# Relational graph layers with edge normalisation, layer norm and log-softmax

A Trainium2 kernel in raw Bass, and a series of changes to it. Each change is traced through the code, then its result is given.

`stage_layer` takes 6656 tiles of 128 edges through a ring of 13 blocks of 64 tiles: SP loads indices, Pool gathers message rows by indirect DMA, and DVE scales each landed block by the factors in `env.big0`. DVE builds one-hot matrices in `hot`, PE multiplies them with the rows into two PSUM accumulators in `sums`, and DVE adds those to `acc`, eight steps to a group. The semaphores `landed`, `scaled`, `hot_ready`, `multiplied` and `added` order that chain, and `free` returns ring blocks to Pool. In the first layer `Norm` computes the edge factors beforehand by scans along the edge list, and PE and ACT turn them into `env.big0`. Other stages build the step and index tables, form the message tables, and finish with log-softmax, a residual and layer norm.

## The inputs

The reference program's inputs, by name, type and shape:

~~~text
x: float32 [50000, 16]
src: int32 [850000]
dst: int32 [850000]
edge_type_6: int32 [850000]
edge_type_8: int32 [850000]
L0_gnn_W: float32 [5, 8, 8]
L0_gnn_Bv: float32 [5, 8]
L1_gnn_W1: float32 [8, 16, 16]
L1_gnn_root1: float32 [16, 16]
L1_gnn_b1: float32 [16]
L1_gnn_W2: float32 [8, 16, 16]
L1_gnn_root2: float32 [16, 16]
L1_gnn_b2: float32 [16]
~~~

## The kernel

This version passes the check below. Parts that the changes do not touch are left out, as marked.

~~~python
import concourse.bass as bass
from concourse import mybir
from contextlib import ExitStack
F32 = mybir.dt.float32
BF16 = mybir.dt.bfloat16
U16 = mybir.dt.uint16
I16 = mybir.dt.int16
I32 = mybir.dt.int32
ALU = mybir.AluOpType
ACT = mybir.ActivationFunctionType
AX = mybir.AxisListType
P = 128
FEAT = 16
NODES1 = 50000
EDGES = 850000
CH = 8
NODES0 = NODES1 // CH
ROW0 = CH * FEAT
TYPES0 = 5
RELS = 8
EPS = 1e-5
TILES = 6656
LISTS = P
PER = TILES // LISTS
COLS = PER * P
LAST_VALID = EDGES - (LISTS - 1) * COLS
FULL_TILES = EDGES // P
WINS = -(-NODES1 // P)
STEPS = 7040
SPAN = 64
SPANS = STEPS // SPAN
GROUP = 8
GROUPS = STEPS // GROUP
RING = 13
RTILES = RING * SPAN
TURNS = TILES // RTILES
HOLD = -(-(WINS - 1 + SPAN - 1) // SPAN)
ACC_WINS = 400
# ... lines 39 to 44 left out
PER_ROUND = 8
TILE_ROUNDS = BLOCKS0 // PER_ROUND
ROUNDS = -(-(FULL_TILES + WINS0) // (SPAN0 * PER_ROUND))
GATES = 220
PARTS = 4
TPW = 7
SETS = WINS0 // TPW
CHUNK = TPW * CH
# ... lines 53 to 55 left out
class Steps:
    def __init__(self, eng, sem, done=0):
        self.eng, self.sem, self.n, self.done = eng, sem, 0, done
    def __call__(self, ins):
        ins.then_inc(self.sem, 1)
        self.n += 1
    def wait(self):
        self.eng.wait_ge(self.sem, self.done + self.n)
class Scope:
    def __init__(self, nc, ctx, prefix):
        self.nc, self.ctx, self.prefix = nc, ctx, prefix
        self.sems = []
        ctx.callback(self.clear)
# ... lines 69 to 72 left out
    def sb(self, name, shape, dt=F32):
        return self.ctx.enter_context(self.nc.sbuf_tensor(f"{self.prefix}_{name}", shape, dt))
    def ps(self, name, shape):
        return self.ctx.enter_context(self.nc.psum_tensor(f"{self.prefix}_{name}", shape, F32))
    def sem(self, name):
        self.sems.append(self.nc.alloc_semaphore(name=f"{self.prefix}_{name}"))
        return self.sems[-1]
    def block(self):
        return self.ctx.enter_context(self.nc.Block())
def fetch(pool, out, table, idx, count, landed):
    for j in range(count):
        pool.indirect_dma_start(out=out[:, j, :], out_offset=None, in_=table,
                                in_offset=bass.IndirectOffsetOnAxis(ap=idx[:, j:j + 1], axis=0)).then_inc(landed, 16)
def load_x(eng, env, x_sb, landed):
    eng.dma_start(x_sb[:, 0:WINS0 - 1, :], env.x[0:(WINS0 - 1) * P * CH, :]
                  .rearrange("(t n o) b -> n t (o b)", n=P, o=CH)).then_inc(landed, 16)
    eng.dma_start(x_sb[0:TAIL0, WINS0 - 1, :], env.x[(WINS0 - 1) * P * CH:NODES1, :]
                  .rearrange("(n o) b -> n (o b)", o=CH)).then_inc(landed, 16)
LIST_PARTS = ((0, 112), (112, 127))
def load_list(eng, to, frm, landed):
    for a, z in LIST_PARTS:
        eng.dma_start(to[a:z, :], frm[a * COLS:z * COLS].rearrange("(p c) -> p c", c=COLS)).then_inc(landed, 16)
    eng.dma_start(to[LISTS - 1:LISTS, 0:LAST_VALID],
                  frm[(LISTS - 1) * COLS:EDGES].rearrange("(p c) -> p c", p=1)).then_inc(landed, 16)
def stage_edges(nc, env):
    width = TYPES0 * ROW0
    with ExitStack() as ctx:
# ... lines 100 to 127 left out
        slot0_i = s.sb("slot0_i", [P, SPAN], I32)
        step_v = s.sb("step_v", [P, SPAN], I16)
        step_v0 = s.sb("step_v0", [P, SPAN], I16)
        first_w = s.sb("first_w", [P, SPAN // GROUP], I32)
        first_w0 = s.sb("first_w0", [P, SPAN // GROUP], I32)
        gate_w = s.sb("gate_w", [P, 2], I32)
        got = s.sb("got", [P, SPAN // PARTS, P], I32)
        pad = s.sb("pad", [16, (TILES * P - EDGES) // 16], I32)
        turn_ps = [s.ps(f"turn_ps{b}", [P, 512]) for b in range(2)]
        mul_ps = s.ps("mul_ps", [P, 2, 512])
        bend_ps = s.ps("bend_ps", [P, 512])
        wide_ps = [s.ps(f"wide_ps{b}", [P, 4, P]) for b in range(2)]
        small_in, x_in, last_in, src_in, type6_in, type8_in, dst_stored, padded, iotas = map(s.sem, (
# ... lines 141 to 155 left out
        def _(sp):
# ... lines 157 to 175 left out
            for t in range(WINS0):
                rows = TAIL0 if t == WINS0 - 1 else P
                sp.wait_ge(read_out, t + 1)
                sp.dma_start(table0[t * P:t * P + rows, :], out[0:rows, t % 2, :]).then_inc(stored[t % 2], 16)
            sp.wait_ge(tables_ready, 1)
            for to, frm in ((env.step_d, step_v), (env.step0_d, step_v0)):
                sp.dma_start(to.rearrange("(p j) -> p j", j=SPAN), frm[0:SPANS, :]).then_inc(tables_out, 16)
            for to, frm in ((env.first_d, first_w), (env.first0_d, first_w0)):
                sp.dma_start(to.rearrange("(p j) -> p j", j=SPAN // GROUP), frm[0:SPANS, :]).then_inc(tables_out, 16)
            sp.dma_start(env.gate_d.rearrange("(p j) -> p j", j=2), gate_w[0:SPANS, :]).then_inc(tables_out, 16)
            sp.wait_ge(tables_out, 80)
            for to, frm in ((env.steps, env.step_d), (env.steps0, env.step0_d), (env.firsts, env.first_d),
                            (env.firsts0, env.first0_d), (env.gate_w, env.gate_d)):
                sp.dma_start(to[:, :], frm.rearrange("(a k) -> a k", a=1)).then_inc(tables_back, 16)
            sp.wait_ge(wide_read, batches)
            sp.dma_start(env.idx0_d, typ6[:, :]).then_inc(idx_out, 16)
            sp.wait_ge(wide_read, 2 * batches)
            sp.dma_start(env.idx1_d, typ8[:, :]).then_inc(idx_out, 16)
            sp.wait_ge(idx_out, 32)
            sp.wait_ge(tables_back, 80)
            sp.wait_ge(dst_stored, 48)
            for b in range(2):
                sp.wait_ge(stored[b], 16 * ((WINS0 + 1 - b) // 2))
        @block.gpsimd
        def _(pool):
            nc.gpsimd.iota(win_id[:, :], pattern=[[1, WINS]], base=0, channel_multiplier=0,
                           allow_small_or_imprecise_dtypes=True).then_inc(iotas, 1)
            nc.gpsimd.iota(step_id[:, :], pattern=[[1, SPAN]], base=0, channel_multiplier=SPAN,
                           allow_small_or_imprecise_dtypes=True).then_inc(iotas, 1)
            nc.gpsimd.iota(env.lane_id[:, :], pattern=[[1, P]], base=0, channel_multiplier=0,
                           allow_small_or_imprecise_dtypes=True).then_inc(iotas, 1)
            nc.gpsimd.iota(env.rel_id[:, :], pattern=[[1, RELS]], base=0, channel_multiplier=0,
                           allow_small_or_imprecise_dtypes=True).then_inc(iotas, 1)
            pool.wait_ge(steps_ready, 1)
            pool.wait_ge(dst_stored, 48)
            rows = env.dst_d.rearrange("(t q) -> t q", q=P)
            for b in range(PARTS):
                if b:
                    pool.wait_ge(got_turned, b * part // 4)
                fetch(pool, got[0:SPANS], rows, step_i[0:SPANS, b * part:(b + 1) * part], part, got_in[b])
        @block.scalar
        def _(act):
            for i in range(CH):
                act.dma_start(rep[i * FEAT:(i + 1) * FEAT, :],
                              env.w0[i:i + 1, :].to_broadcast([FEAT, TYPES0 * CH])).then_inc(small_in, 16)
            act.dma_start(bias_in[:, :], env.b0.rearrange("(a t) o -> a (t o)", a=1)).then_inc(small_in, 16)
            act.dma_start(env.ident[:, :], env.eye).then_inc(small_in, 16)
            act.wait_ge(x_in, 32)
            def stage(t):
                if t > 1:
                    act.wait_ge(turned, t - 1)
                nc.scalar.copy(xt[:, t % 2, :], x_sb[:, t, :]).then_inc(staged, 1)
            stage(0)
            for t in range(WINS0):
                if t + 1 < WINS0:
                    stage(t + 1)
                act.wait_ge(turned, t + 1)
                if t > 1:
                    act.wait_ge(multiplied, t - 1)
                nc.scalar.copy(x_turned[:, t % 2, :], turn_ps[t % 2][:, 0:P]).then_inc(back, 1)
                act.wait_ge(multiplied, t + 1)
                if t > 1:
                    act.wait_ge(stored[t % 2], 16 * (t // 2))
                nc.scalar.copy(out[:, t % 2, 0:512], mul_ps[:, 0, :])
                nc.scalar.copy(out[:, t % 2, 512:width], mul_ps[:, 1, 0:width - 512]).then_inc(read_out, 1)
            def turned_lists(to, done):
                view = to[:, :].rearrange("q (p k) -> q k p", k=PER)
                for n in range(batches):
                    act.wait_ge(wide_turned, done + n + 1)
                    nc.scalar.copy(view[:, 4 * n:4 * n + 4, :], wide_ps[n % 2][:, :, :]).then_inc(wide_read, 1)
            act.wait_ge(idx0_ready, 1)
            turned_lists(typ6, 0)
            by_step = env.local[:, :].rearrange("e (p j) -> e j p", j=SPAN)
            for n in range(SPAN // 4):
                act.wait_ge(got_turned, n + 1)
                nc.scalar.copy(by_step[:, 4 * n:4 * n + 4, :], turn_ps[n % 2][:, :].rearrange(
                    "e (j p) -> e j p", j=4)[:, :, 0:SPANS]).then_inc(got_used, 1)
            act.wait_ge(idx1_ready, 1)
            turned_lists(typ8, batches)
        @block.tensor
        def _(pe):
# ... lines 257 to 260 left out
            pe.wait_ge(mix_ready, 1)
            def turn(t):
                pe.wait_ge(staged, t + 1)
                if t > 1:
                    pe.wait_ge(back, t - 1)
                nc.tensor.transpose(turn_ps[t % 2][:, 0:P], xt[:, t % 2, :], env.ident[:, :]).then_inc(turned, 1)
            turn(0)
            for t in range(WINS0):
# ... lines 269 to 273 left out
                for k, (a, z) in enumerate(((0, 512), (512, width))):
                    nc.tensor.matmul(mul_ps[:, k, 0:z - a], x_turned[:, t % 2, :], mix[:, a:z], start=True, stop=False)
                    last = nc.tensor.matmul(mul_ps[:, k, 0:z - a], one_row[:, :], bias_row[:, a:z],
                                            start=False, stop=True)
                last.then_inc(multiplied, 1)
            def turn_lists(ready, done):
                pe.wait_ge(ready, 1)
                for n in range(batches):
                    if done + n > 1:
                        pe.wait_ge(wide_read, done + n - 1)
                    for j in range(4):
                        k = 4 * n + j
                        last = nc.tensor.transpose(wide_ps[n % 2][:, j, :], flat[:, k * P:(k + 1) * P], env.ident[:, :])
                    last.then_inc(wide_turned, 1)
            turn_lists(idx0_ready, 0)
            pe.wait_ge(back, WINS0)
            for n in range(SPAN // 4):
# ... lines 291 to 294 left out
                for j in range(4):
                    k = (4 * n + j) % part
                    last = nc.tensor.transpose(turn_ps[n % 2][:, j * P:j * P + SPANS],
                                               got[0:SPANS, k, :].bitcast(F32), env.ident[0:SPANS, 0:SPANS])
                last.then_inc(got_turned, 1)
            turn_lists(idx1_ready, batches)
        @block.vector
        def _(dve):
# ... lines 303 to 362 left out
            st(nc.vector.tensor_scalar(turn_n[:, :], step_t[:, :], float(RTILES), None, ALU.is_ge))
            for k in range(2, TURNS):
                st.wait()
                st(nc.vector.scalar_tensor_tensor(turn_n[:, :], step_t[:, :], float(k * RTILES), turn_n[:, :],
                                                  ALU.is_ge, ALU.add))
            st(nc.vector.tensor_scalar(slot0_i[:, :], step_i[:, :], RTILES0 - 1, None, ALU.bitwise_and))
            st.wait()
            st(nc.vector.scalar_tensor_tensor(slot_f[:, :], turn_n[:, :], -float(RTILES), step_t[:, :],
                                              ALU.mult, ALU.add))
            st(nc.vector.scalar_tensor_tensor(step_v0[:, :], slot0_i[:, :], float(GROUP), step_c[:, :],
                                              ALU.mult, ALU.add))
            st.wait()
            st(nc.vector.scalar_tensor_tensor(step_v[:, :], slot_f[:, :], float(GROUP), step_c[:, :],
# ... lines 376 to 390 left out
            for b in range(PARTS):
# ... lines 392 to 397 left out
                dve.sem_inc(got_ready, 1)
            dve.wait_ge(wide_turned, batches)
            dve.wait_ge(type8_in, 48)
            st(nc.vector.scalar_tensor_tensor(flat[:, :], src[:, :], float(RELS), typ8[:, :], ALU.mult, ALU.add))
            st.wait()
            dve.sem_inc(idx1_ready, 1)
def stage_sum0(nc, env):
    with ExitStack() as ctx:
# ... lines 406 to 419 left out
            def load(k):
                return eng.value_load(gate[0:1, bass.ds(k, 1)])
# ... lines 422 to 429 left out
        def _(sp):
            def body(b, turn, k):
                sp.wait_ge(free, k + 1)
                sp.dma_start(idx[:, b, :], env.idx0_d[:, bass.ds(k * SPAN0, SPAN0)]).then_inc(idx_in[b], 16)
            each_block(sp, env.gate_t, NODES0, TILE_ROUNDS, body)
        @block.gpsimd
        def _(pool):
            pool.wait_ge(start, 1)
            def body(b, turn, k):
                pool.wait_ge(idx_in[b], (turn + 1) * 16)
                pool.sem_inc(claimed, 1)
                fetch(pool, rows[:, b * SPAN0:(b + 1) * SPAN0], env.table0, idx[:, b], SPAN0, landed[b])
            each_block(pool, env.gate_t, NODES0, TILE_ROUNDS, body)
        @block.tensor
        def _(pe):
            pe.wait_ge(start, 1)
            pe.sem_inc(free, 2)
            def body(b, turn, k):
                with pe.If(pe.value_load(env.gate_t[0:1, bass.ds(k, 1)]) < NODES0):
                    pe.wait_ge(landed[b], (turn + 1) * (16 * SPAN0))
                for g in range(per):
                    _, where = nc.values_load_multi_w_load_instructions(
                        env.steps0[0:1, bass.ds(k * SPAN0 + g * GROUP, GROUP)], engines=[pe.engine],
                        min_val=0, max_val=RTILES0 * GROUP - 1)
                    pe.wait_ge(hot_ready, k * per + g + 1)
                    pe.wait_ge(added, k * per + g + 1)
                    for c in range(2):
                        nc.tensor.matmul(ps[g % 2][:, c * 512:(c + 1) * 512], zero[:, 0:P], zero[:, :],
                                         start=True, stop=False, skip_group_check=True)
                    for j, v in enumerate(where):
                        last = nc.tensor.matmul(ps[g % 2][:, bass.ds((v % GROUP) * ROW0, ROW0)], hot[:, g % 2, j, :],
                                                rows[:, bass.ds(v // GROUP, 1), :].rearrange("e a f -> e (a f)"),
                                                start=False, stop=True, skip_group_check=True)
                    last.then_inc(multiplied, 1)
                pe.sem_inc(free, 1)
            each_block(pe, env.gate_w, WINS0, ROUNDS, body)
        @block.vector
        def _(dve):
            nc.vector.memset(zero[:, :], 0.0)
            nc.vector.memset(env.acc0[:, :, :], 0.0)
            nc.vector.tensor_copy(iota_ps[:, 0:P], env.lane_id[:, :])
            nc.vector.memset(rows[:, :, :], 0.0).then_inc(start, 1)
            dve.wait_ge(start, 1)
            dve.sem_inc(added, 2)
            def body(b, turn, k):
                def add(g):
                    first = dve.value_load(env.firsts0[0:1, bass.ds(k * per + g, 1)], min_val=0, max_val=WINS0)
                    at = env.acc0[:, bass.ds(first, GROUP), :]
                    dve.wait_ge(multiplied, k * per + g + 1)
                    dve.wait_ge(added, k * per + g + 2)
                    nc.vector.tensor_tensor(at, at, ps[g % 2][:, :].rearrange("n (w f) -> n w f", f=ROW0),
                                            ALU.add).then_inc(added, 1)
                for g in range(per):
                    if g > 1:
                        add(g - 2)
                    local = env.local[:, bass.ds(k * SPAN0 + g * GROUP, GROUP)]
                    nc.vector.tensor_tensor(hot[:, g % 2, :, :], iota_ps[:, 0:P].unsqueeze(1).to_broadcast(
                        [P, GROUP, P]), local.unsqueeze(2).to_broadcast([P, GROUP, P]), ALU.is_equal
                        ).then_inc(hot_ready, 1)
                add(per - 2)
                add(per - 1)
            each_block(dve, env.gate_w, WINS0, ROUNDS, body)
# ... lines 492 to 510 left out
class Table:
# ... lines 512 to 552 left out
        def turn(t):
            pe.wait_ge(self.staged, t + 1)
            if t > 1:
                pe.wait_ge(self.back, t - 1)
            nc.tensor.transpose(self.turn_ps[t % 2][:, 0:P], self.xt[:, t % 2, :],
                                self.env.ident[:, :]).then_inc(self.turned, 1)
# ... lines 559 to 570 left out
    def act(self, act):
        nc = self.nc
        act.wait_ge(self.values_ready, 1)
        def stage(t):
            if t > 1:
                act.wait_ge(self.turned, t - 1)
            nc.scalar.copy(self.xt[:, t % 2, :], self.values[:, t, :]).then_inc(self.staged, 1)
        def turn_back(t):
            act.wait_ge(self.turned, t + 1)
            if t > 1:
                act.wait_ge(self.multiplied, t - 1)
            nc.scalar.copy(self.x_turned[:, t % 2, :], self.turn_ps[t % 2][:, 0:P]).then_inc(self.back, 1)
        stage(0)
        stage(1)
        turn_back(0)
        for t in range(WINS0):
            if t + 1 < WINS0:
                turn_back(t + 1)
            if t + 2 < WINS0:
                stage(t + 2)
            act.wait_ge(self.multiplied, t + 1)
            if t > 1:
                act.wait_ge(self.stored[t % 2], (t // 2) * self.per_tile())
            nc.scalar.copy(self.out[:, t % 2, 0:512], self.mul_ps[t % 2][:, 0, :]).then_inc(self.read_out, 1)
    def dve(self, dve):
        nc = self.nc
        for t in range(WINS0):
            dve.wait_ge(self.multiplied, t + 1)
            if t > 1:
                dve.wait_ge(self.stored[t % 2], (t // 2) * self.per_tile())
# ... lines 601 to 603 left out
    def per_tile(self):
        return 16 if self.root_d is None else 32
    def sp(self, sp):
        for t in range(WINS0):
# ... lines 608 to 614 left out
            if self.root_d is not None:
                at = slice(t * P * CH, (t + 1) * P * CH)
                sp.dma_start(self.root_d[at, :].rearrange("(n o) c -> n (o c)", o=CH),
                             self.out[:, t % 2, self.width:]).then_inc(self.stored[t % 2], 16)
        for b in range(2):
            sp.wait_ge(self.stored[b], self.per_tile() * ((WINS0 + 1 - b) // 2))
# ... lines 621 to 632 left out
        def _(sp):
            sp.wait_ge(zeroed, 1)
            load_x(sp, env, x_sb, loaded)
            tb.load_weights(sp)
            sp.wait_ge(x1_ready, 1)
            sp.dma_start(env.x1_d.rearrange("(t n o) b -> n t (o b)", n=P, o=CH), x_sb[:, :, :]).then_inc(x1_stored, 16)
            tb.sp(sp)
            sp.wait_ge(x1_stored, 16)
        @block.scalar
        def _(act):
            act.wait_ge(var_ready, 1)
            nc.scalar.activation(var[:, :], var[:, :], ACT.Sqrt).then_inc(rooted, 1)
            tb.act(act)
        @block.tensor
        def _(pe):
            tb.pe(pe)
        @block.vector
        def _(dve):
            st = Steps(dve, step)
            nc.vector.memset(x_sb[:, WINS0 - 1, :], 0.0).then_inc(zeroed, 1)
            tb.make_mix(dve)
            dve.wait_ge(loaded, 32)
            layer0 = env.acc0[:, 0:WINS0, :]
            st(nc.vector.tensor_tensor(x_sb[:, :, :], x_sb[:, :, :], layer0, ALU.add))
            st.wait()
            def root():
                dve.sem_inc(var_ready, 1)
                dve.wait_ge(rooted, 1)
            layer_norm(nc, st, x_sb[:, :, :].rearrange("p t (o b) -> p (t o) b", b=FEAT),
                       layer0.rearrange("p t (o b) -> p (t o) b", b=FEAT), mean[:, :], var[:, :], slots, root)
            dve.sem_inc(x1_ready, 1)
            dve.sem_inc(tb.values_ready, 1)
            tb.dve(dve)
class Norm:
    def __init__(self, nc, env, s, ps):
        self.nc, self.env = nc, env
        s = Scope(nc, s.ctx, s.prefix + "n")
        self.count = env.big0
        self.norm = env.big1
        self.junk = env.big1[:, :].bitcast(BF16)[:, 0:COLS]
        both = env.big2[:, :].bitcast(BF16)
        self.in_first, self.in_last = both[:, 0:COLS], both[:, COLS:2 * COLS]
        self.mine = self.in_first
        self.rel = env.big3[:, :].bitcast(BF16)[:, 0:COLS]
        self.keep = env.big3[:, :].bitcast(BF16)[:, COLS:2 * COLS + 1]
        small = ps[:, 3584:4096]
        self.ends_ps = small[0:RELS, 0:2 * P].rearrange("r (j p) -> r j p", j=2)
        self.start_ps = small[:, 2 * P:2 * P + 2 * RELS].rearrange("p (j r) -> p j r", j=2)
        self.wide_ps = small[:, 0:2 * P].rearrange("p (j q) -> p j q", j=2)
        self.turn_ps = [ps[:, b * 512:(b + 1) * 512].rearrange("q (k p) -> q k p", k=4) for b in (5, 6)]
        self.before = s.sb("before", [P, 1], I32)
        self.after = s.sb("after", [P, 1], I32)
        self.flag = s.sb("flag", [P, 2])
        self.wide = s.sb("wide", [P, 2, P])
        self.cont_row = s.sb("cont_row", [P, P])
        self.pass_row = s.sb("pass_row", [P, P])
        self.back_row = s.sb("back_row", [P, P])
        self.ends = s.sb("ends", [P, 2, RELS])
        self.carry_in = s.sb("carry_in", [RELS, 2, P])
        self.carry_row = s.sb("carry_row", [RELS, 2, P])
        self.start_row = s.sb("start_row", [RELS, 2, P])
        self.start = s.sb("start", [P, 2, RELS])
        (self.padded, self.type_in, self.dst_in, self.summed, self.wide_ready, self.wide_turned, self.turned,
         self.rows_ready, self.returned, self.step, self.norm_ready, self.list_turned, self.list_read) = map(s.sem, (
             "padded", "type_in", "dst_in", "summed", "wide_ready", "wide_turned", "turned", "rows_ready", "returned",
             "nstep", "norm_ready", "list_turned", "list_read"))
        self.batches = PER // 4
    def sp(self, sp):
        env = self.env
        sp.wait_ge(self.padded, 1)
        sp.dma_start(self.count[:, :].bitcast(I32), env.dst_d.rearrange("(p c) -> p c", c=COLS)
                     ).then_inc(self.dst_in, 16)
        sp.dma_start(self.before[1:P, :], env.dst_d[0:(P - 1) * COLS].rearrange("(p c) -> p c", c=COLS)
                     [:, COLS - 1:COLS]).then_inc(self.dst_in, 16)
        sp.dma_start(self.after[0:P - 1, :], env.dst_d[COLS:P * COLS].rearrange("(p c) -> p c", c=COLS)
                     [:, 0:1]).then_inc(self.dst_in, 16)
        load_list(sp, self.norm[:, :].bitcast(I32), env.type8, self.type_in)
    def pe(self, pe):
        nc, ident = self.nc, self.env.ident
        pe.wait_ge(self.wide_ready, 1)
        for j in range(2):
            nc.tensor.transpose(self.wide_ps[:, j, :], self.wide[:, j, :], ident[:, :]).then_inc(self.wide_turned, 1)
        pe.wait_ge(self.summed, 1)
        for j in range(2):
            nc.tensor.transpose(self.ends_ps[:, j, :], self.ends[:, j, :], ident[:, :]).then_inc(self.turned, 1)
        pe.wait_ge(self.rows_ready, 1)
        for j in range(2):
            nc.tensor.transpose(self.start_ps[:, j, :], self.start_row[:, j, :],
                                ident[0:RELS, 0:RELS]).then_inc(self.returned, 1)
        pe.wait_ge(self.norm_ready, 1)
        for n in range(self.batches):
            if n > 1:
                pe.wait_ge(self.list_read, n - 1)
            for j in range(4):
                k = 4 * n + j
                last = nc.tensor.transpose(self.turn_ps[n % 2][:, j, :], self.norm[:, k * P:(k + 1) * P], ident[:, :])
            last.then_inc(self.list_turned, 1)
    def act(self, act):
        view = self.env.big0[:, :].rearrange("q (p k) -> q k p", k=PER)
        for n in range(self.batches):
            act.wait_ge(self.list_turned, n + 1)
            self.nc.scalar.copy(view[:, 4 * n:4 * n + 4, :], self.turn_ps[n % 2]).then_inc(self.list_read, 1)
    def dve(self, dve):
        nc, env = self.nc, self.env
        st = Steps(dve, self.step)
        nc.vector.memset(self.before[:, :], -1)
        nc.vector.memset(self.after[:, :], NODES1 + 1)
        nc.vector.memset(self.norm[:, :].bitcast(I32)[:, LAST_VALID:], 0).then_inc(self.padded, 1)
        dst = self.count[:, :].bitcast(I32)
        typ = self.norm[:, :].bitcast(I32)
        dve.wait_ge(self.dst_in, 48)
        st(nc.vector.tensor_tensor(self.keep[:, 1:COLS], dst[:, 1:COLS], dst[:, 0:COLS - 1], ALU.is_equal))
        st(nc.vector.memset(self.keep[:, 0:1], 1.0))
        st(nc.vector.tensor_tensor(self.keep[:, COLS:COLS + 1], dst[:, COLS - 1:COLS], self.after[:, :], ALU.is_equal))
        st(nc.vector.tensor_tensor(self.flag[:, 0:1], dst[:, 0:1], self.before[:, :], ALU.is_equal))
        st(nc.vector.tensor_tensor(self.flag[:, 1:2], dst[:, 0:1], dst[:, COLS - 1:COLS], ALU.is_equal))
        first = self.carry_col(st, dst, 0)
        last = self.carry_col(st, dst, 1)
        st(nc.vector.memset(self.carry_in[:, :, :], 0.0))
        st(nc.vector.memset(self.start_row[:, :, :], 0.0))
        st(nc.vector.memset(self.pass_row[:, :], 0.0))
# ... lines 754 to 793 left out
        st.wait()
        dve.sem_inc(self.rows_ready, 1)
        dve.wait_ge(self.returned, 2)
        st(nc.vector.tensor_copy(self.start[:, :, :], self.start_ps[:, :, :]))
        st.wait()
        count = self.count
        for r in range(RELS):
            st(nc.vector.tensor_scalar(self.mine, self.rel, float(r), None, ALU.is_equal))
            st.wait()
            st(nc.vector.tensor_tensor_scan(count[:, :], self.keep[:, 0:COLS], self.mine, self.start[:, 0, r:r + 1],
                                            ALU.mult, ALU.add))
            st.wait()
            st(nc.vector.tensor_tensor_scan(count[:, ::-1], self.keep[:, COLS:0:-1], count[:, ::-1],
                                            self.start[:, 1, r:r + 1], ALU.mult, ALU.max))
            st.wait()
            st(nc.vector.copy_predicated(self.norm[:, :], self.mine.bitcast(U16), count[:, :]))
            st.wait()
        st(nc.vector.tensor_scalar_max(self.norm[:, :], self.norm[:, :], 1.0))
        st.wait()
# ... lines 813 to 815 left out
    def carry_col(self, st, dst, j):
        col = self.start[:, j, 0:1]
        at = 0 if j == 0 else COLS - 1
        st(self.nc.vector.tensor_copy(col, dst[:, at:at + 1]))
        return col
def stage_layer(nc, env, name, table, bias, first_layer):
    with ExitStack() as ctx:
        s = Scope(nc, ctx, name)
        rows = s.sb("rows", [P, RTILES, FEAT])
        idx = s.sb("idx", [P, RING, SPAN], I32)
        hot = s.sb("hot", [P, 2, GROUP, P])
        zero = s.sb("zero", [1, P])
        bias_in = s.sb("bias_in", [P, FEAT])
        ps = s.ps("ps", [P, 8 * 512])
        free, claimed, started, hot_ready, multiplied, added, scale_ready, scaled, root_in, other_in, bias_added = map(
            s.sem, ("free", "claimed", "started", "hot_ready", "multiplied", "added", "scale_ready", "scaled",
                    "root_in", "other_in", "bias_added"))
        idx_in = [s.sem(f"idx_in{b}") for b in range(RING)]
        landed = [s.sem(f"landed{b}") for b in range(RING)]
        norm = Norm(nc, env, s, ps) if first_layer else None
        sums = [ps[:, b * 512:b * 512 + GROUP * FEAT] for b in range(2)]
        lane_ps = ps[:, 2 * 512:2 * 512 + P]
        scale_ps = ps[:, 3 * 512:3 * 512 + SPAN]
        acc, root = env.acc, env.root
        per = SPAN // GROUP
        by_node = lambda d: d.rearrange("(w n) f -> n w f", n=P)
        block = s.block()
        @block.sync
        def _(sp):
            for b in range(RING):
                sp.dma_start(idx[:, b, :], env.idx1_d[:, b * SPAN:(b + 1) * SPAN]).then_inc(idx_in[b], 16)
            if norm:
                norm.sp(sp)
            sp.dma_start(bias_in[:, :], bias.rearrange("(a c) -> a c", a=1).to_broadcast([P, FEAT])
                         ).then_inc(root_in, 16)
            sp.wait_ge(started, 1)
            if first_layer:
                sp.dma_start(root, by_node(env.root1_d)).then_inc(root_in, 16)
            else:
                sp.dma_start(env.x1, by_node(env.x1_d)).then_inc(other_in, 16)
            with sp.Fori(0, TURNS - 1) as i:
                for b in range(RING):
                    sp.wait_ge(landed[b], (i + 1) * (16 * SPAN))
                    sp.dma_start(idx[:, b, :], env.idx1_d[:, bass.ds((i + 1) * RTILES + b * SPAN, SPAN)]
                                 ).then_inc(idx_in[b], 16)
            if not first_layer:
                sp.wait_ge(other_in, 16)
        @block.gpsimd
        def _(pool):
            pool.sem_inc(free, RING)
            with pool.Fori(0, TURNS) as i:
                for b in range(RING):
                    pool.wait_ge(idx_in[b], (i + 1) * 16)
                    pool.wait_ge(free, i * RING + b + 1)
                    pool.sem_inc(claimed, 1)
                    fetch(pool, rows[:, b * SPAN:(b + 1) * SPAN], table, idx[:, b], SPAN, landed[b])
        if norm:
            @block.scalar
            def _(act):
                norm.act(act)
        @block.tensor
        def _(pe):
            if norm:
                norm.pe(pe)
            pe.wait_ge(started, 1)
            def span(m):
                for g in range(per):
                    _, where = nc.values_load_multi_w_load_instructions(
                        env.steps[0:1, bass.ds(m * SPAN + g * GROUP, GROUP)], engines=[pe.engine],
                        min_val=0, max_val=RTILES * GROUP - 1)
                    pe.wait_ge(hot_ready, m * per + g + 1)
                    pe.wait_ge(added, m * per + g + 1)
                    nc.tensor.matmul(sums[g % 2], zero[:, :], zero[:, :], start=True, stop=False,
                                     skip_group_check=True)
                    for j, v in enumerate(where):
                        last = nc.tensor.matmul(sums[g % 2][:, bass.ds((v % GROUP) * FEAT, FEAT)], hot[:, g % 2, j, :],
                                                rows[:, bass.ds(v // GROUP, 1), :].rearrange("e a f -> e (a f)"),
                                                start=False, stop=True, skip_group_check=True)
                    last.then_inc(multiplied, 1)
            with pe.Fori(0, HOLD) as m:
                pe.wait_ge(scaled, m + 1)
                span(m)
            with pe.Fori(HOLD, TURNS * RING) as m:
                pe.wait_ge(scaled, m + 1)
                span(m)
                pe.sem_inc(free, 1)
            with pe.Fori(TURNS * RING, SPANS) as m:
                span(m)
        @block.vector
        def _(dve):
            if norm:
                norm.dve(dve)
                dve.wait_ge(norm.list_read, norm.batches)
            nc.vector.memset(zero[:, :], 0.0)
            nc.vector.memset(acc[:, :, :], 0.0)
            nc.vector.tensor_copy(lane_ps, env.lane_id[:, :]).then_inc(started, 1)
            dve.wait_ge(started, 1)
            dve.sem_inc(added, 2)
            def span(m):
                def add(g):
                    first = dve.value_load(env.firsts[0:1, bass.ds(m * per + g, 1)], min_val=0, max_val=WINS - 1)
                    at = acc[:, bass.ds(first, GROUP), :]
                    dve.wait_ge(multiplied, m * per + g + 1)
                    dve.wait_ge(added, m * per + g + 2)
                    nc.vector.tensor_tensor(at, at, sums[g % 2].rearrange("n (w f) -> n w f", f=FEAT), ALU.add
                                            ).then_inc(added, 1)
                for g in range(per):
                    if g > 1:
                        add(g - 2)
                    local = env.local[:, bass.ds(m * SPAN + g * GROUP, GROUP)]
                    nc.vector.tensor_tensor(hot[:, g % 2, :, :], lane_ps.unsqueeze(1).to_broadcast([P, GROUP, P]),
                                            local.unsqueeze(2).to_broadcast([P, GROUP, P]), ALU.is_equal
                                            ).then_inc(hot_ready, 1)
                add(per - 2)
                add(per - 1)
            with dve.Fori(0, TURNS) as i:
                for b in range(RING):
                    m = i * RING + b
                    at = rows[:, b * SPAN:(b + 1) * SPAN, :]
                    nc.vector.tensor_copy(scale_ps, env.big0[:, bass.ds(m * SPAN, SPAN)]).then_inc(scale_ready, 1)
                    dve.wait_ge(scale_ready, m + 1)
                    dve.wait_ge(landed[b], (i + 1) * (16 * SPAN))
                    nc.vector.tensor_tensor(at, at, scale_ps.unsqueeze(2).to_broadcast([P, SPAN, FEAT]),
                                            ALU.mult).then_inc(scaled, 1)
                    span(m)
            with dve.Fori(TURNS * RING, SPANS) as m:
                span(m)
            dve.wait_ge(root_in, 32 if first_layer else 16)
            nc.vector.tensor_tensor(root, root, bias_in[:, :].unsqueeze(1).to_broadcast([P, CH * WINS0, FEAT]),
                                    ALU.add).then_inc(bias_added, 1)
            dve.wait_ge(bias_added, 1)
            dve.wait_ge(added, GROUPS + 2)
            nodes = acc[:, 0:CH * WINS0, :]
            nc.vector.tensor_tensor(nodes, nodes, root, ALU.add).then_inc(bias_added, 1)
            dve.wait_ge(bias_added, 2)
            if first_layer:
                nc.vector.tensor_scalar(nodes, nodes, 0.0, None, ALU.max).then_inc(bias_added, 1)
                dve.wait_ge(bias_added, 3)
def stage_middle(nc, env, weights, table):
    with ExitStack() as ctx:
# ... lines 956 to 961 left out
        def _(sp):
            tb.load_weights(sp)
            tb.sp(sp)
        @block.scalar
        def _(act):
            tb.act(act)
        @block.tensor
        def _(pe):
            tb.pe(pe)
        @block.vector
        def _(dve):
            tb.make_mix(dve)
            dve.sem_inc(tb.values_ready, 1)
            tb.dve(dve)
# ... lines 976 to 984 left out
        def _(sp):
            for c in range(TPW):
                sp.wait_ge(finished, c + 1)
                a, z = c * CHUNK, min((c + 1) * CHUNK, WINS - 1)
                sp.dma_start(env.out[a * P:z * P, :].rearrange("(w n) f -> n w f", n=P), env.acc[:, a:z, :]
                             ).then_inc(stored, 16)
            rest = NODES1 - (WINS - 1) * P
            sp.dma_start(env.out[(WINS - 1) * P:NODES1, :], env.acc[0:rest, WINS - 1, :]).then_inc(stored, 16)
            sp.wait_ge(stored, 16 * (TPW + 1))
        @block.scalar
        def _(act):
            for c in range(TPW):
                here = env.acc[:, c * CHUNK:(c + 1) * CHUNK, :]
                act.wait_ge(asked, c * 3 + 1)
                nc.scalar.activation(big[:, :, :], here, ACT.Exp).then_inc(answered, 1)
                act.wait_ge(asked, c * 3 + 2)
                nc.scalar.activation(stat1[:, :], stat1[:, :], ACT.Ln).then_inc(answered, 1)
                act.wait_ge(asked, c * 3 + 3)
                nc.scalar.activation(stat2[:, :], stat2[:, :], ACT.Sqrt).then_inc(answered, 1)
        @block.vector
        def _(dve):
            st = Steps(dve, step)
            stat = lambda v: v.unsqueeze(2).to_broadcast([P, CHUNK, FEAT])
            for c in range(TPW):
                here = env.acc[:, c * CHUNK:(c + 1) * CHUNK, :]
                x1 = env.x1[:, c * CHUNK:(c + 1) * CHUNK, :]
                def ask(n):
                    dve.sem_inc(asked, 1)
                    dve.wait_ge(answered, c * 3 + n)
                st(nc.vector.tensor_reduce(stat1[:, :], here, AX.X, ALU.max))
                st.wait()
                st(nc.vector.tensor_tensor(here, here, stat(stat1[:, :]), ALU.subtract))
                st.wait()
                ask(1)
                st(nc.vector.tensor_reduce(stat1[:, :], big[:, :, :], AX.X, ALU.add))
                st.wait()
                ask(2)
                st(nc.vector.tensor_tensor(here, here, stat(stat1[:, :]), ALU.subtract))
                st.wait()
                st(nc.vector.tensor_tensor(here, here, x1, ALU.add))
                st.wait()
                layer_norm(nc, st, here, big[:, :, :], stat1[:, :], stat2[:, :], CHUNK, lambda: ask(3))
                dve.sem_inc(finished, 1)
class Env:
    pass
def gnn_layers(nc, x, src, dst, type6, type8, w0, b0, w1, root1, bias1, w2, root2, bias2, eye, out):
# ... lines 1031 to 1033 left out
    dram = lambda name, shape, dt=F32: nc.dram_tensor(name, shape, dt, kind="Internal").ap()
    env.dst_d = dram("dst_d", (TILES * P,), I32)
    env.idx0_d = dram("idx0_d", (P, TILES), I32)
    env.idx1_d = dram("idx1_d", (P, TILES), I32)
    env.step_d = dram("step_d", (STEPS,), I16)
    env.step0_d = dram("step0_d", (STEPS,), I16)
    env.first_d = dram("first_d", (GROUPS,), I32)
    env.first0_d = dram("first0_d", (GROUPS,), I32)
    env.gate_d = dram("gate_d", (GATES,), I32)
    env.table0 = dram("table0", (NODES0 * TYPES0, ROW0))
    nodes = WINS0 * CH * P
    table1 = dram("table1", (NODES1 * RELS, FEAT))
    table2 = dram("table2", (nodes * RELS, FEAT))
    env.root1_d = dram("root1_d", (nodes, FEAT))
    env.x1_d = dram("x1_d", (nodes, FEAT))
    with ExitStack() as ctx:
        ctx.enter_context(nc.allow_non_contiguous_dma(reason="single columns of the edge list; nodes by window"))
        s = Scope(nc, ctx, "all")
        env.ident = s.sb("ident", [P, P])
        env.lane_id = s.sb("lane_id", [P, P])
        env.rel_id = s.sb("rel_id", [P, RELS])
        env.local = s.sb("local", [P, STEPS], BF16)
        env.steps = s.sb("steps", [1, STEPS], I16)
        env.firsts = s.sb("firsts", [1, GROUPS], I32)
        with ExitStack() as early:
            e = Scope(nc, early, "early")
            env.steps0 = e.sb("steps0", [1, STEPS], I16)
            env.firsts0 = e.sb("firsts0", [1, GROUPS], I32)
            env.gate_w = e.sb("gate_w", [1, GATES], I32)
            env.gate_t = e.sb("gate_t", [1, GATES], I32)
            stage_edges(nc, env)
# ... lines 1065 to 1078 left out
def kernel(**inputs):
# ... lines 1080 to 1087 left out
    for name in names:
# ... lines 1089 to 1093 left out
        args.append(nc.dram_tensor(f"in_{name}_dram", a.shape, _mybir.dt.from_np(a.dtype), kind="ExternalInput").ap())
    args.append(nc.dram_tensor("out_0_dram", (NODES1, FEAT), _mybir.dt.float32, kind="ExternalOutput").ap())
# ... lines 1096 to 1099 left out
~~~

## The check

Each version is built for the chip and then run in the instruction-level simulator with its race detector on. The run must end, and the outputs must be finite and agree with the reference within bounds. A version can fail by a data race (a PSUM bank conflict among them), a semaphore race, a deadlock, NaN or inf, wrong values, a read of memory that it has not written, or a refusal by the build. The simulator fills memory that was never written with NaN and refuses most reads of bytes that still belong to an earlier tile.

## Change 1, to the kernel above

This one passes the check and is taken as given; a later change starts from it.

~~~diff
--- before.py
+++ after.py
@@ -693,9 +693,10 @@
         self.start_row = s.sb("start_row", [RELS, 2, P])
         self.start = s.sb("start", [P, 2, RELS])
         (self.padded, self.type_in, self.dst_in, self.summed, self.wide_ready, self.wide_turned, self.turned,
-         self.rows_ready, self.returned, self.step, self.norm_ready, self.list_turned, self.list_read) = map(s.sem, (
+         self.rows_ready, self.returned, self.step, self.norm_ready, self.list_turned, self.list_read,
+         self.keep_ready, self.keep_out, self.keep_read, self.keep_back) = map(s.sem, (
              "padded", "type_in", "dst_in", "summed", "wide_ready", "wide_turned", "turned", "rows_ready", "returned",
-             "nstep", "norm_ready", "list_turned", "list_read"))
+             "nstep", "norm_ready", "list_turned", "list_read", "keep_ready", "keep_out", "keep_read", "keep_back"))
         self.batches = PER // 4
     def sp(self, sp):
         env = self.env
~~~

## Change 2, on top of change 1

~~~diff
--- before.py
+++ after.py
@@ -664,7 +664,7 @@
             dve.sem_inc(tb.values_ready, 1)
             tb.dve(dve)
 class Norm:
-    def __init__(self, nc, env, s, ps):
+    def __init__(self, nc, env, s, ps, hot):
         self.nc, self.env = nc, env
         s = Scope(nc, s.ctx, s.prefix + "n")
         self.count = env.big0
@@ -674,12 +674,18 @@
         self.in_first, self.in_last = both[:, 0:COLS], both[:, COLS:2 * COLS]
         self.mine = self.in_first
         self.rel = env.big3[:, :].bitcast(BF16)[:, 0:COLS]
-        self.keep = env.big3[:, :].bitcast(BF16)[:, COLS:2 * COLS + 1]
+        self.keep = env.big3[:, :].bitcast(BF16)[:, COLS:2 * COLS + 2]
+        self.keep_ps = ps[:, 0:3584].bitcast(BF16)
+        self.keep_turn_ps = ps[:, 3584:4096].bitcast(BF16)
+        self.keep_turned = hot[:, 0, :, :].rearrange("p a b -> p (a b)").bitcast(BF16)
+        self.keep_at = [c * P for c in range(PER)] + [COLS + 2 - P]
+        self.keep_sets = [self.keep_at[n:n + CH] for n in range(0, PER + 1, CH)]
         small = ps[:, 3584:4096]
         self.ends_ps = small[0:RELS, 0:2 * P].rearrange("r (j p) -> r j p", j=2)
         self.start_ps = small[:, 2 * P:2 * P + 2 * RELS].rearrange("p (j r) -> p j r", j=2)
         self.wide_ps = small[:, 0:2 * P].rearrange("p (j q) -> p j q", j=2)
         self.turn_ps = [ps[:, b * 512:(b + 1) * 512].rearrange("q (k p) -> q k p", k=4) for b in (5, 6)]
+        self.ident = s.sb("ident", [P, P], BF16)
         self.before = s.sb("before", [P, 1], I32)
         self.after = s.sb("after", [P, 1], I32)
         self.flag = s.sb("flag", [P, 2])
@@ -710,6 +716,19 @@
         load_list(sp, self.norm[:, :].bitcast(I32), env.type8, self.type_in)
     def pe(self, pe):
         nc, ident = self.nc, self.env.ident
+        pe.wait_ge(self.keep_ready, 1)
+        for n, starts in enumerate(self.keep_sets):
+            if n:
+                pe.wait_ge(self.keep_read, n)
+            for j, a in enumerate(starts):
+                last = nc.tensor.transpose(self.keep_turn_ps[:, j * P:(j + 1) * P], self.keep[:, a:a + P],
+                                           self.ident[:, :])
+            last.then_inc(self.keep_out, 1)
+            pe.wait_ge(self.keep_read, n + 1)
+            for j, a in enumerate(starts):
+                last = nc.tensor.transpose(self.keep_ps[:, a:a + P], self.keep_turned[:, j * P:(j + 1) * P],
+                                           self.ident[:, :])
+            last.then_inc(self.keep_back, 1)
         pe.wait_ge(self.wide_ready, 1)
         for j in range(2):
             nc.tensor.transpose(self.wide_ps[:, j, :], self.wide[:, j, :], ident[:, :]).then_inc(self.wide_turned, 1)
@@ -729,6 +748,12 @@
                 last = nc.tensor.transpose(self.turn_ps[n % 2][:, j, :], self.norm[:, k * P:(k + 1) * P], ident[:, :])
             last.then_inc(self.list_turned, 1)
     def act(self, act):
+        for n, starts in enumerate(self.keep_sets):
+            act.wait_ge(self.keep_out, n + 1)
+            if n:
+                act.wait_ge(self.keep_back, n)
+            width = len(starts) * P
+            self.nc.scalar.copy(self.keep_turned[:, 0:width], self.keep_turn_ps[:, 0:width]).then_inc(self.keep_read, 1)
         view = self.env.big0[:, :].rearrange("q (p k) -> q k p", k=PER)
         for n in range(self.batches):
             act.wait_ge(self.list_turned, n + 1)
@@ -741,10 +766,14 @@
         nc.vector.memset(self.norm[:, :].bitcast(I32)[:, LAST_VALID:], 0).then_inc(self.padded, 1)
         dst = self.count[:, :].bitcast(I32)
         typ = self.norm[:, :].bitcast(I32)
+        st(nc.vector.tensor_copy(self.ident[:, :], env.ident[:, :]))
+        st(nc.vector.memset(self.keep[:, COLS + 1:COLS + 2], 0.0))
         dve.wait_ge(self.dst_in, 48)
         st(nc.vector.tensor_tensor(self.keep[:, 1:COLS], dst[:, 1:COLS], dst[:, 0:COLS - 1], ALU.is_equal))
         st(nc.vector.memset(self.keep[:, 0:1], 1.0))
         st(nc.vector.tensor_tensor(self.keep[:, COLS:COLS + 1], dst[:, COLS - 1:COLS], self.after[:, :], ALU.is_equal))
+        st.wait()
+        dve.sem_inc(self.keep_ready, 1)
         st(nc.vector.tensor_tensor(self.flag[:, 0:1], dst[:, 0:1], self.before[:, :], ALU.is_equal))
         st(nc.vector.tensor_tensor(self.flag[:, 1:2], dst[:, 0:1], dst[:, COLS - 1:COLS], ALU.is_equal))
         first = self.carry_col(st, dst, 0)
@@ -798,13 +827,14 @@
         st(nc.vector.tensor_copy(self.start[:, :, :], self.start_ps[:, :, :]))
         st.wait()
         count = self.count
+        dve.wait_ge(self.keep_back, len(self.keep_sets))
         for r in range(RELS):
             st(nc.vector.tensor_scalar(self.mine, self.rel, float(r), None, ALU.is_equal))
             st.wait()
-            st(nc.vector.tensor_tensor_scan(count[:, :], self.keep[:, 0:COLS], self.mine, self.start[:, 0, r:r + 1],
+            st(nc.vector.tensor_tensor_scan(count[:, :], self.keep_ps[:, 0:COLS], self.mine, self.start[:, 0, r:r + 1],
                                             ALU.mult, ALU.add))
             st.wait()
-            st(nc.vector.tensor_tensor_scan(count[:, ::-1], self.keep[:, COLS:0:-1], count[:, ::-1],
+            st(nc.vector.tensor_tensor_scan(count[:, ::-1], self.keep_ps[:, COLS:0:-1], count[:, ::-1],
                                             self.start[:, 1, r:r + 1], ALU.mult, ALU.max))
             st.wait()
             st(nc.vector.copy_predicated(self.norm[:, :], self.mine.bitcast(U16), count[:, :]))
@@ -833,7 +863,7 @@
                     "root_in", "other_in", "bias_added"))
         idx_in = [s.sem(f"idx_in{b}") for b in range(RING)]
         landed = [s.sem(f"landed{b}") for b in range(RING)]
-        norm = Norm(nc, env, s, ps) if first_layer else None
+        norm = Norm(nc, env, s, ps, hot) if first_layer else None
         sums = [ps[:, b * 512:b * 512 + GROUP * FEAT] for b in range(2)]
         lane_ps = ps[:, 2 * 512:2 * 512 + P]
         scale_ps = ps[:, 3 * 512:3 * 512 + SPAN]
~~~

The change copies `keep` into PSUM as `keep_ps` through two bf16 transposes per window, staged in `hot`, and both scans read it there. Two things are to be checked: whether `keep_out`, `keep_read` and `keep_back` order every reuse of `keep_turn_ps` and `keep_turned`, and whether `keep_ps` holds columns 0 to `COLS` intact until the last scan, beside the other users of `ps`.

In set `n` PE fills up to eight 128-column windows of `keep_turn_ps`, which is bank 7, and raises `keep_out` on the last transpose; PE matmuls complete in program order. ACT copies behind `keep_out` at `n + 1`. PE writes bank 7 again only behind `keep_read`, and the `wide_ps` transposes there follow `keep_read` at 7. ACT rewrites `keep_turned` behind `keep_back` at `n`, when PE has finished reading the previous set. Every reuse is ordered.

`keep_at` has 53 starts, 0 to 6528 by 128 and then 6530, in six sets of 8 and one of 5. They fill bf16 columns 0 to 6657 within banks 0 to 6, and `keep` is written through 6657 before `keep_ready`. All starts are even, so each 2-byte pair fills one aligned word, as the Trainium skill's PSUM page asks.

DVE waits for `keep_back` at 7, and each scan takes one PSUM tensor. `turn_ps` is written behind `norm_ready`, from the `norm` that the loop completes; `lane_ps`, `scale_ps` and `sums` come after `norm.dve`. Columns 0 to `COLS` stay intact.

Verdict: it passes the check.

Result: the version passed the check.

## Change 3, to the kernel above

This one passes the check and is taken as given; a later change starts from it.

~~~diff
--- before.py
+++ after.py
@@ -27,7 +27,8 @@
 FULL_TILES = EDGES // P
 WINS = -(-NODES1 // P)
 STEPS = 7040
-SPAN = 64
+SPAN_BITS = 6
+SPAN = 1 << SPAN_BITS
 SPANS = STEPS // SPAN
 GROUP = 8
 GROUPS = STEPS // GROUP
@@ -131,6 +132,7 @@
         first_w = s.sb("first_w", [P, SPAN // GROUP], I32)
         first_w0 = s.sb("first_w0", [P, SPAN // GROUP], I32)
         gate_w = s.sb("gate_w", [P, 2], I32)
+        need = s.sb("need", [P, 1], I32)
         got = s.sb("got", [P, SPAN // PARTS, P], I32)
         pad = s.sb("pad", [16, (TILES * P - EDGES) // 16], I32)
         turn_ps = [s.ps(f"turn_ps{b}", [P, 512]) for b in range(2)]
@@ -183,16 +185,17 @@
             for to, frm in ((env.first_d, first_w), (env.first0_d, first_w0)):
                 sp.dma_start(to.rearrange("(p j) -> p j", j=SPAN // GROUP), frm[0:SPANS, :]).then_inc(tables_out, 16)
             sp.dma_start(env.gate_d.rearrange("(p j) -> p j", j=2), gate_w[0:SPANS, :]).then_inc(tables_out, 16)
-            sp.wait_ge(tables_out, 80)
+            sp.dma_start(env.need_d.rearrange("(p j) -> p j", j=1), need[0:SPANS, :]).then_inc(tables_out, 16)
+            sp.wait_ge(tables_out, 96)
             for to, frm in ((env.steps, env.step_d), (env.steps0, env.step0_d), (env.firsts, env.first_d),
-                            (env.firsts0, env.first0_d), (env.gate_w, env.gate_d)):
+                            (env.firsts0, env.first0_d), (env.gate_w, env.gate_d), (env.needs, env.need_d)):
                 sp.dma_start(to[:, :], frm.rearrange("(a k) -> a k", a=1)).then_inc(tables_back, 16)
             sp.wait_ge(wide_read, batches)
             sp.dma_start(env.idx0_d, typ6[:, :]).then_inc(idx_out, 16)
             sp.wait_ge(wide_read, 2 * batches)
             sp.dma_start(env.idx1_d, typ8[:, :]).then_inc(idx_out, 16)
             sp.wait_ge(idx_out, 32)
-            sp.wait_ge(tables_back, 80)
+            sp.wait_ge(tables_back, 96)
             sp.wait_ge(dst_stored, 48)
             for b in range(2):
                 sp.wait_ge(stored[b], 16 * ((WINS0 + 1 - b) // 2))
@@ -366,6 +369,9 @@
                 st(nc.vector.scalar_tensor_tensor(turn_n[:, :], step_t[:, :], float(k * RTILES), turn_n[:, :],
                                                   ALU.is_ge, ALU.add))
             st(nc.vector.tensor_scalar(slot0_i[:, :], step_i[:, :], RTILES0 - 1, None, ALU.bitwise_and))
+            st(nc.vector.tensor_scalar(need[:, :], step_i[:, SPAN - 1:SPAN], SPAN_BITS, None, ALU.logical_shift_right))
+            st.wait()
+            st(nc.vector.tensor_scalar(need[:, :], need[:, :], 1.0, None, ALU.add))
             st.wait()
             st(nc.vector.scalar_tensor_tensor(slot_f[:, :], turn_n[:, :], -float(RTILES), step_t[:, :],
                                               ALU.mult, ALU.add))
@@ -835,7 +841,6 @@
         norm = Norm(nc, env, s, ps) if first_layer else None
         sums = [ps[:, b * 512:b * 512 + GROUP * FEAT] for b in range(2)]
         lane_ps = ps[:, 2 * 512:2 * 512 + P]
-        scale_ps = ps[:, 3 * 512:3 * 512 + SPAN]
         acc, root = env.acc, env.root
         per = SPAN // GROUP
         by_node = lambda d: d.rearrange("(w n) f -> n w f", n=P)
@@ -869,10 +874,19 @@
                     pool.wait_ge(free, i * RING + b + 1)
                     pool.sem_inc(claimed, 1)
                     fetch(pool, rows[:, b * SPAN:(b + 1) * SPAN], table, idx[:, b], SPAN, landed[b])
-        if norm:
-            @block.scalar
-            def _(act):
+        @block.scalar
+        def _(act):
+            if norm:
                 norm.act(act)
+                act.wait_ge(norm.list_read, norm.batches)
+            with act.Fori(0, TURNS) as i:
+                for b in range(RING):
+                    act.wait_ge(landed[b], (i + 1) * (16 * SPAN))
+                    for j in range(SPAN):
+                        at = rows[:, b * SPAN + j, :]
+                        last = nc.scalar.activation(at, at, ACT.Copy,
+                                                    scale=env.big0[:, bass.ds((i * RING + b) * SPAN + j, 1)])
+                    last.then_inc(scaled, 1)
         @block.tensor
         def _(pe):
             if norm:
@@ -892,15 +906,16 @@
                                                 rows[:, bass.ds(v // GROUP, 1), :].rearrange("e a f -> e (a f)"),
                                                 start=False, stop=True, skip_group_check=True)
                     last.then_inc(multiplied, 1)
+            def wait_tiles(m):
+                need = pe.value_load(env.needs[0:1, bass.ds(m, 1)], min_val=1, max_val=TURNS * RING)
+                pe.wait_ge(scaled, need)
             with pe.Fori(0, HOLD) as m:
-                pe.wait_ge(scaled, m + 1)
+                wait_tiles(m)
                 span(m)
-            with pe.Fori(HOLD, TURNS * RING) as m:
-                pe.wait_ge(scaled, m + 1)
+            with pe.Fori(HOLD, SPANS) as m:
+                wait_tiles(m)
                 span(m)
                 pe.sem_inc(free, 1)
-            with pe.Fori(TURNS * RING, SPANS) as m:
-                span(m)
         @block.vector
         def _(dve):
             if norm:
@@ -928,17 +943,7 @@
                                             ).then_inc(hot_ready, 1)
                 add(per - 2)
                 add(per - 1)
-            with dve.Fori(0, TURNS) as i:
-                for b in range(RING):
-                    m = i * RING + b
-                    at = rows[:, b * SPAN:(b + 1) * SPAN, :]
-                    nc.vector.tensor_copy(scale_ps, env.big0[:, bass.ds(m * SPAN, SPAN)]).then_inc(scale_ready, 1)
-                    dve.wait_ge(scale_ready, m + 1)
-                    dve.wait_ge(landed[b], (i + 1) * (16 * SPAN))
-                    nc.vector.tensor_tensor(at, at, scale_ps.unsqueeze(2).to_broadcast([P, SPAN, FEAT]),
-                                            ALU.mult).then_inc(scaled, 1)
-                    span(m)
-            with dve.Fori(TURNS * RING, SPANS) as m:
+            with dve.Fori(0, SPANS) as m:
                 span(m)
             dve.wait_ge(root_in, 32 if first_layer else 16)
             nc.vector.tensor_tensor(root, root, bias_in[:, :].unsqueeze(1).to_broadcast([P, CH * WINS0, FEAT]),
@@ -1040,6 +1045,7 @@
     env.first_d = dram("first_d", (GROUPS,), I32)
     env.first0_d = dram("first0_d", (GROUPS,), I32)
     env.gate_d = dram("gate_d", (GATES,), I32)
+    env.need_d = dram("need_d", (SPANS,), I32)
     env.table0 = dram("table0", (NODES0 * TYPES0, ROW0))
     nodes = WINS0 * CH * P
     table1 = dram("table1", (NODES1 * RELS, FEAT))
@@ -1055,6 +1061,7 @@
         env.local = s.sb("local", [P, STEPS], BF16)
         env.steps = s.sb("steps", [1, STEPS], I16)
         env.firsts = s.sb("firsts", [1, GROUPS], I32)
+        env.needs = s.sb("needs", [1, SPANS], I32)
         with ExitStack() as early:
             e = Scope(nc, early, "early")
             env.steps0 = e.sb("steps0", [1, STEPS], I16)
~~~

## Change 4, on top of change 2

~~~diff
--- before.py
+++ after.py
@@ -766,8 +766,6 @@
         nc.vector.memset(self.norm[:, :].bitcast(I32)[:, LAST_VALID:], 0).then_inc(self.padded, 1)
         dst = self.count[:, :].bitcast(I32)
         typ = self.norm[:, :].bitcast(I32)
-        st(nc.vector.tensor_copy(self.ident[:, :], env.ident[:, :]))
-        st(nc.vector.memset(self.keep[:, COLS + 1:COLS + 2], 0.0))
         dve.wait_ge(self.dst_in, 48)
         st(nc.vector.tensor_tensor(self.keep[:, 1:COLS], dst[:, 1:COLS], dst[:, 0:COLS - 1], ALU.is_equal))
         st(nc.vector.memset(self.keep[:, 0:1], 1.0))
~~~

The change removes the vector-engine instructions in `Norm.dve` that copy `env.ident` into `self.ident` and set column `COLS + 1` of `keep` to zero. Two things are to be checked: whether column `COLS + 1` of `keep` holds finite, written data when the last window is transposed, and whether `self.ident` holds the bf16 identity before the first transpose that `keep_ready` admits.

The writes to `keep` that remain ahead of `keep_ready` cover column 0, columns 1 to `COLS - 1`, and column `COLS`. Column `COLS + 1` = 6657 gets no value from `Norm` any more. Only the window that starts at `COLS + 2 - P` = 6530 reads it, the fifth window of the seventh set. That gap is met last: 52 windows are transposed before it.

`self.ident` is taken by `s.sb("ident", [P, P], BF16)` within the first layer's scope. Up to `dve.sem_inc(self.keep_ready, 1)` DVE now writes `before`, `after`, the tail of `norm` and columns of `keep`. The DMAs in `Norm.sp` fill `count`, `before`, `after` and `norm`, and ACT's first copy waits for `keep_out`.

PE's first wait is `pe.wait_ge(self.keep_ready, 1)`, and its first transpose takes `keep` columns 0 to 127, all written, with `self.ident[:, :]`. Nothing has written that tile's 256 bytes per partition since the scope took them. Earlier stages used and gave back SBUF, so these bytes can still belong to an earlier stage's tile, and the simulator refuses such a read. A chip would take whatever bytes are there in place of an identity.

Verdict: it reads memory that it has not written, or goes out of bounds.

Result: the version read memory that it had not written, or went out of bounds.

~~~text
RuntimeError: Attempt to read data for sbuf tensor l1n_ident (id: 73) accessed memory that's potentially conflicting with
  - ed_got (line 74, 
~~~

## Change 5, on top of change 3

This one passes the check and is taken as given; later changes start from it.

~~~diff
--- before.py
+++ after.py
@@ -833,8 +833,8 @@
         zero = s.sb("zero", [1, P])
         bias_in = s.sb("bias_in", [P, FEAT])
         ps = s.ps("ps", [P, 8 * 512])
-        free, claimed, started, hot_ready, multiplied, added, scale_ready, scaled, root_in, other_in, bias_added = map(
-            s.sem, ("free", "claimed", "started", "hot_ready", "multiplied", "added", "scale_ready", "scaled",
+        free, claimed, started, hot_ready, multiplied, added, scaled, root_in, other_in, bias_added = map(
+            s.sem, ("free", "claimed", "started", "hot_ready", "multiplied", "added", "scaled",
                     "root_in", "other_in", "bias_added"))
         idx_in = [s.sem(f"idx_in{b}") for b in range(RING)]
         landed = [s.sem(f"landed{b}") for b in range(RING)]
~~~

## Change 6, on top of change 5

~~~diff
--- before.py
+++ after.py
@@ -906,16 +906,15 @@
                                                 rows[:, bass.ds(v // GROUP, 1), :].rearrange("e a f -> e (a f)"),
                                                 start=False, stop=True, skip_group_check=True)
                     last.then_inc(multiplied, 1)
-            def wait_tiles(m):
-                need = pe.value_load(env.needs[0:1, bass.ds(m, 1)], min_val=1, max_val=TURNS * RING)
-                pe.wait_ge(scaled, need)
             with pe.Fori(0, HOLD) as m:
-                wait_tiles(m)
+                pe.wait_ge(scaled, m + 1)
                 span(m)
-            with pe.Fori(HOLD, SPANS) as m:
-                wait_tiles(m)
+            with pe.Fori(HOLD, TURNS * RING) as m:
+                pe.wait_ge(scaled, m + 1)
                 span(m)
                 pe.sem_inc(free, 1)
+            with pe.Fori(TURNS * RING, SPANS) as m:
+                span(m)
         @block.vector
         def _(dve):
             if norm:
~~~

The change replaces the tensor engine's wait on a count from `env.needs` with `m + 1` on `scaled`, and the spans from `TURNS * RING` on neither wait nor increment `free`. Two things are to be checked: whether the waits on `scaled` cover every tile that each `span(m)` reads, those last spans included, and whether `free`, `landed` and `scaled` let every wait be met.

Span `m` covers steps 64m to 64m + 63, and a step's tile is never above its step, since window borders count as extra steps. Its tiles lie in blocks up to `m`. ACT raises `scaled` once per block, on the last of 64 activations in its strict FIFO, 8 * 13 = 104 times. `pe.wait_ge(scaled, m + 1)` therefore covers spans 0 to 103. Spans 104 to 109 come after the wait for 104 in PE's program, when all 6656 tiles are scaled.

Pool's block `k` needs `free` at `k + 1`. It gives 13 first, and spans 8 to 103 give 96, so 109 stand against 104. For `k` from 13 the last increment needed follows span `k - 5`, which waits for blocks up to `k - 5` only; SP's refill waits for an earlier `landed`. Each chain runs backwards and closes no circle.

Span `m` releases the slot of block `m - 8`, scaled by then, whose tiles at a lag of 390 are last read by step 64m - 59, in group 8m - 8. PE's last wait in span `m`, `added` at 8m + 8 with two initial, puts groups through 8m + 5 behind it.

Verdict: it passes the check.

Result: the version passed the check.
